# A change to a kernel

A Trainium2 kernel in raw Bass. Each change is traced through the code before it is run; then its result is given, and at the end why.

## The inputs

From the reference program:

~~~python
kernel_name = 'mk_gnn_ffn_d1_gnn_r8_d37eb0'
~~~

The reference program's inputs, by name, type and shape:

~~~text
x: float32 [6250, 256]
src: int32 [100000]
dst: int32 [100000]
L0_gnn_W1: float32 [512, 256]
L0_gnn_g1: float32 [512]
L0_gnn_b1: float32 [512]
L0_gnn_W2: float32 [256, 512]
L0_gnn_g2: float32 [256]
L0_gnn_b2: float32 [256]
L0_ffn_W1: float32 [256, 1024]
L0_ffn_b1: float32 [1024]
L0_ffn_Wg: float32 [1024, 8]
L0_ffn_bg: float32 [8]
L0_ffn_Wd: float32 [8, 1024, 256]
L0_ffn_bd: float32 [8, 256]
~~~

## The kernel

This version passes the check below. Parts that the changes do not touch are left out, as marked.

~~~python
from contextlib import ExitStack
import concourse.bass as bass
from concourse import mybir
F32, F16, I32, F32R = mybir.dt.float32, mybir.dt.float16, mybir.dt.int32, mybir.dt.float32r
I16, U8 = mybir.dt.int16, mybir.dt.uint8
ACT = mybir.ActivationFunctionType
ALU = mybir.AluOpType
AX = mybir.AxisListType
P = 128
N, C, IC, HID, NEXP, NE = 6250, 256, 512, 1024, 8, 100000
EPS = 1e-5
NT = -(-N // P)
NP_ = NT * P
LAST = N - (NT - 1) * P
KC, KI, KH = C // P, IC // P, HID // P
WIN = 5
NW = N // WIN
SB = 250
NSB = N // SB
KEYS = WIN * NT
DENSE = (28, 30)
LAG = (3, 1)
NADJ = max(DENSE)
NG = NT - DENSE[0]
NBUILT = NT - NADJ
HALF = 64
WJ = -(-HALF // WIN)
WP = NADJ * P // HALF
WB = P // HALF * WJ
GPB = WB // 2
OHR = 6
TPG = 17
SLOTS = TPG * P
PARTS = (6, 6, 5)
PT = len(PARTS)
BT = max(PARTS)
GR = 6
AHEAD = 14
GOR = 4
XT = 16
ITEMS = NT + -(-NE // (XT * P))
NTE = -(-NE // P)
ROW = 8
NROWS = 12784
EPAD = 800 * P
FAR = 8191
EW = 1024
EROWS = EPAD // EW
FULL = NE // EW // 32 * 32
assert N <= FAR and FULL + 1 == NE // EW and NE % EW
T1SCALE = 2048.0
XSCALE = 2048.0
HR = 4
XITEMS = -(-NT // 2)
W1ITEMS = KC * HID // 512
WDITEMS = NEXP * KH // 2
NABS = KH * NEXP // 2
NITEM = NABS + XITEMS + W1ITEMS + WDITEMS
RAWR, PARTR = 4, 3
def gnn_ffn_kernel(nc, x, src, dst, w1t, g1, b1, w2t, g2, b2, fw1, fb1, fwg, fbg, fwd, fbd, out, upto=99):
    with ExitStack() as ctx:
        m = Names()
        m.sem = lambda name: ctx.enter_context(nc.semaphore(name))
        early = ctx.enter_context(ExitStack())
        m.early = []
        def short_sem(name):
            m.early.append(early.enter_context(nc.semaphore(name)))
            return m.early[-1]
        m.short_sem = short_sem
        middle = ctx.enter_context(ExitStack())
        m.middle = []
        def middle_sem(name):
            m.middle.append(middle.enter_context(nc.semaphore(name)))
            return m.middle[-1]
        m.middle_sem = middle_sem
        base = 16512
        def at(name, off, shape, dt):
            return nc.alloc_sbuf_tensor_at(name, shape, dt, offset=base + off)
        R1, R2, R3, R4, R5 = 0, 52224, 102400, 152576, 177664
        END = 229368 - base
        m.at = at
        m.r1, m.r2, m.r3, m.r4, m.r5 = R1, R2, R3, R4, R5
        m.x = at("x_sb", R2, [P, NT, C], F32)
        m.table1 = at("table1", R1, [P, NT, 2 * C], F16)
        m.table2 = at("table2", R2, [P, NT, 2 * C], F16)
        m.agg1 = at("agg1", R2, [P, KC, NP_], F32)
        m.agg2 = at("agg2", R1, [P, KC, NP_], F32)
        m.adj = at("adj", R3, [P, 3, P, NT], F16)
        m.grows = at("grows", R3 + 37632, [P, GR, BT, 2 * C], F16)
        m.tmp_g = at("tmp_g", R1 + 50176, [P, 2, C], F32)
        m.xrows = at("xrows", R3 + 37632, [P, XT, 2 * C], F16)
        m.oh_x = at("oh_x", R3 + 54016, [P, XT, P], F16)
        m.wd_at, m.rows_at = R1, R1 + 4 * NEXP * KH * C
        m.ff_at = m.rows_at + 50784
        m.ring_at = m.ff_at + 36864
        assert m.ring_at + 24576 <= R5 + 2 * WJ * WP * 4
        m.rows = at("rows", m.rows_at, [P, NT, RW], F32)
        m.w1 = at("fw1_parts", m.ff_at, [P, W1ITEMS, 2, 512], F16)
        m.h01 = at("h01", R1, [P, 2, NP_], F32)
        m.h23 = at("h23", R3, [P, 2, NP_], F32)
        m.end = END
        take = Place(m, R5)
        def small(name, shape, dt):
            return take(name, [P, *shape], dt)
        m.keyrem = small("keyrem", [2, WJ, WP], F32)
        m.gsrc = small("gsrc", [NG, TPG], I32)
        m.gloc = small("gloc", [NG, TPG], F32)
        m.id32 = small("id32", [P], F32)
        m.id16 = small("id16", [P], F16)
        m.iota_r = small("iota_r", [P], F16)
        m.iota_k = small("iota_k", [KEYS + 1], F16)
        m.ones = small("ones", [P], F32)
        m.disP = small("disP", [NT], F32)
        m.disA = small("disA", [NT], F32)
        m.dis2 = small("dis2", [NT], F32)
        m.mean = small("mean", [NT], F32)
        m.rstd = small("rstd", [NT], F32)
        m.levels = small("levels", [1], I32)
        m.bstart = small("bstart", [NT + 1], F32)
        m.bn_g1 = small("bn_g1", [KI], F32)
        m.bn_b1 = small("bn_b1", [KI], F32)
        m.bn_g2 = small("bn_g2", [KC], F32)
        m.bn_b2 = small("bn_b2", [KC], F32)
        m.aff_a1 = small("aff_a1", [KI], F32)
        m.aff_b1 = small("aff_b1", [KI], F32)
        m.scale2 = small("scale2", [1], F32)
        m.sc_col = small("sc_col", [8], F32)
        m.alpha = small("alpha", [KH], F32)
        m.beta = small("beta", [KH], F32)
        m.inv_g = small("inv_g", [1], F32)
        m.w1_scale = small("w1_scale", [1], F32)
        m.unscale = small("unscale", [1], F32)
        m.b1f = small("b1f", [KH], F32)
        m.gsum, m.bsum, m.hsum = small("gsum", [KH], F32), small("bsum", [KH], F32), small("hsum", [1], F32)
        spare = Place(m, R3 + 37632 + GR * BT * 4 * C)
        m.asum, m.pw_asum, m.pw_rb = spare("asum", [P, NABS], F32), spare("pw_asum", [P, KH], F32), spare("pw_rb", [P, KH], F32)
        m.pw_prod, m.pw_inv = spare("pw_prod", [P, KH], F32), spare("pw_inv", [P, KH], F32)
        m.pw_low, m.pw_one = spare("pw_low", [P, 1], F32), spare("pw_one", [1, 2], F32)
        assert spare.next <= R5
        m.reg_base = small("reg_base", [NEXP], F32)
        m.tile_row = small("tile_row", [64], I32)
        m.tile_exp = small("tile_exp", [64], I32)
        m.stats1 = small("stats1", [KI, NSB, 6], F32)
        m.stats2 = m.at("stats2", R5 + take.next - R5 - KI * NSB * 24, [P, KC, NT, 6], F32)
        m.work = take.next
        m.ps = ctx.enter_context(nc.psum_tensor("ps", [P, 8, 512], F32))
        m.src_pad = nc.dram_tensor("src_pad", [EPAD], I32, kind="Internal").ap()
        m.dst_pad = nc.dram_tensor("dst_pad", [EPAD], I32, kind="Internal").ap()
        m.packed = nc.dram_tensor("packed", [EPAD], I32, kind="Internal").ap()
        m.edge_rows = nc.dram_tensor("edge_rows", [NROWS, P], I32, kind="Internal").ap()
        m.xn_dram = nc.dram_tensor("xn_dram", [NP_, 2 * C], F16, kind="Internal").ap()
        m.w1_dram = nc.dram_tensor("w1_dram", [W1ITEMS, P, 2 * 512], F16, kind="Internal").ap()
        m.wd_dram = nc.dram_tensor("wd_dram", [WDITEMS, P, 2 * 512], F16, kind="Internal").ap()
        m.table_dram = nc.dram_tensor("table_dram", [NP_, 2 * C], F16, kind="Internal").ap()
        m.adj_dram = nc.dram_tensor("adj_dram", [NADJ, P, P, NT], F16, kind="Internal").ap()
        m.sorted_rows = nc.dram_tensor("sorted_rows", [(NEXP + 1) * REG, RW], F32, kind="Internal").ap()
        m.prob_dram = nc.dram_tensor("prob_dram", [NP_, 1], F32, kind="Internal").ap()
        m.s_chain, m.chained = m.sem("chain"), 0
        args = Names()
        args.x, args.src, args.dst, args.out = x, src, dst, out
        args.w1t, args.g1, args.b1, args.w2t, args.g2, args.b2 = w1t, g1, b1, w2t, g2, b2
        args.fw1, args.fb1, args.fwg, args.fbg, args.fwd, args.fbd = fw1, fb1, fwg, fbg, fwd, fbd
        m.agg = aggregate_tensors(m)
        m.w1_raw, m.s_w1raw = at("w1_raw", R3, [P, KC, IC], F32), m.middle_sem("d_raw")
        lead = prepare(nc, m, args)
        if upto < 2: return m
        aggregate(nc, m, args, 0, m.table1, m.agg1, m.disA, lead)
        if upto < 3: return m
        linear(nc, m, args)
        early.close()
        middle.close()
        if upto < 4: return m
        aggregate(nc, m, args, 1, m.table2, m.agg2, m.disP)
        if upto < 5: return m
        m.gw = gate_weights(m)
        finish_gnn(nc, m, args)
        if upto < 6: return m
        ffn(nc, m, args)
        return m
class Names:
    pass
class Place:
    def __init__(self, m, start):
# ... lines 184 to 200 left out
        last = dve.scalar_tensor_tensor(y, t, 1.5, y, ALU.add, ALU.mult)
# ... lines 202 to 206 left out
def prepare(nc, m, a):
# ... lines 208 to 216 left out
    at = lambda name, off, shape, dt: m.at(name, off, shape, dt)
    dst_i, src_i = at("dst_i", m.r1, [HP, EW], I32), at("src_i", m.r1 + 4096, [HP, EW], I32)
    words, low_i = at("words", m.r1 + 8192, [HP, EW], I32), at("low_i", m.r1 + 12288, [HP, EW], I32)
    oh_l, oh_h = at("oh_l", m.r1 + 16384, [HP, NH, P], F16), at("oh_h", m.r1 + 18432, [HP, NH, NT], F16)
    below = at("below", m.r1 + 19232, [HP, NH, NT], F16)
    near = at("near", m.r3 + 12544, [P, NT, P], I32)
    take = Place(m, m.r3 + 37632)
# ... lines 224 to 227 left out
    assert take.next <= m.r3 + 37632 + GR * BT * 4 * C
# ... lines 229 to 233 left out
    step, lastrow = take("step", [P, P], F32), take("lastrow", [1, P], F32)
# ... lines 235 to 264 left out
    def sync(sp):
# ... lines 266 to 277 left out
        sp.dma_start(m.edge_rows, bass.AP(m.packed.tensor, 0, [[ROW, NROWS], [1, P]])).then_inc(s_rows, 16)
# ... lines 279 to 322 left out
    def gpsimd(pool):
# ... lines 324 to 341 left out
        def gather(q):
            for i in range(*COUNTS[q]):
                pool.indirect_dma_start(near[:, i, :], None, m.packed.rearrange("(t p) -> t p", p=P),
                                        bass.IndirectOffsetOnAxis(ap=rowi[:, i:i + 1], axis=0)).then_inc(s_near[q], 16)
        for q in range(len(EARLY) + 1):
            gather(q)
        for mat in (m.id32, m.id16, step, lastrow):
# ... lines 349 to 357 left out
        for j in range(WJ):
            pool.indirect_dma_start(edges[:, j, :], None, m.edge_rows,
                                    bass.IndirectOffsetOnAxis(ap=wi8[:, j:j + 1], axis=0)).then_inc(s_edges, 16)
        for q in range(len(EARLY) + 1, len(COUNTS)):
            gather(q)
        pool.affine_select(out=step[:, :], in_=step[:, :], compare_op=ALU.not_equal, fill=-1.0,
# ... lines 364 to 371 left out
        pool.affine_select(out=step[:, :], in_=step[:, :], compare_op=ALU.not_equal, fill=1.0,
# ... lines 373 to 376 left out
        for c in range(NR):
            pool.indirect_dma_start(lrow[:, c, :], None, m.edge_rows,
                                    bass.IndirectOffsetOnAxis(ap=lidx[:, c:c + 1], axis=0)).then_inc(s_lrow, 16)
        pool.wait_ge(s_gsrc, 1)
        pool.wait_ge(s_out, 16 * len(STORES))
    def tensor(pe):
# ... lines 383 to 412 left out
        pe.matmul(m.ps[:, 3, 0:NT], step[:, :], first[:, 0:NT], start=True, stop=False)
# ... lines 414 to 431 left out
    def vector(dve):
# ... lines 433 to 446 left out
        dve.scalar_tensor_tensor(half_words[:, :, 0], src_i[:, :], 2.0, low_i[:, :], ALU.mult, ALU.subtract).then_inc(s_words, 1)
# ... lines 448 to 501 left out
        link(dve.tensor_tensor(keyw[:, :, :], halves_of(edges[:, :, :])[:, :, :, 1], w5[:, :].unsqueeze(2).to_broadcast([WP, WJ, P]), ALU.subtract))
# ... lines 503 to 529 left out
        for i in range(NT):
            if i == LISTS:
                dve.wait_ge(s_lrow, 16 * NR)
                for c in range(NR):
                    dve.tensor_scalar(lloc[:, c, :], halves_of(lrow[:, :, :])[:, c, :, 1], gcol[:, c:c + 1], None, ALU.subtract)
# ... lines 535 to 540 left out
            dve.scalar_tensor_tensor(m.table1[:, i, C:], m.x[:, i, :], scale[:, i:i + 1], m.table1[:, i, :C],
                                     ALU.mult, ALU.subtract).then_inc(s_lo, 1)
# ... lines 543 to 568 left out
    order, at, extra = [], [], list(range(NBUILT, NG))
# ... lines 570 to 576 left out
def groups_of(step):
    if step < 0:
        return range(0)
    return range(min(GPB + AHEAD * step, GPB * NADJ), min(GPB + AHEAD * (step + 1), GPB * NADJ))
# ... lines 581 to 599 left out
    a.at, a.at_i, a.blk_i = take("x_at", [P, 1], F32), take("x_at_i", [1, 1], I32), take("x_blk_i", [1, 1], I32)
# ... lines 601 to 621 left out
def convert(m, a, args):
# ... lines 623 to 697 left out
    def low(dve, n):
# ... lines 699 to 702 left out
        if what == "x":
            k = min(2, NT - 2 * i)
            out = parts(n)[:, 0:512 * k].rearrange("p (t h c) -> p t h c", h=2, c=C)
            last = dve.tensor_tensor(out[:, :, 1, :], raw(n)[:, 0:C * k].rearrange("p (t c) -> p t c", c=C), out[:, :, 0, :], ALU.subtract)
        elif what == "w1":
            last = dve.scalar_tensor_tensor(parts(n)[:, 512:], raw(n), m.w1_scale[:, 0:1], parts(n)[:, 0:512], ALU.mult, ALU.subtract)
        else:
            k = i % (KH // 2)
            for t in range(2):
                last = dve.scalar_tensor_tensor(parts(n)[:, 512 + t * C:512 + (t + 1) * C], raw(n)[:, t * C:(t + 1) * C],
                                                m.alpha[:, 2 * k + t:2 * k + t + 1], parts(n)[:, t * C:(t + 1) * C], ALU.mult, ALU.subtract)
# ... lines 714 to 734 left out
        last = dve.tensor_scalar(a.oh_k[:, n % OHR, i, :], m.iota_k[:, :], m.keyrem[:, 0, j, w:w + 1], None, ALU.is_equal)
# ... lines 736 to 741 left out
    at = 0
    for i in range(2):
        keys = window(2 * g + i)[2] * NT
        last = pe.matmul(m.ps[:, n % 3, at:at + keys], a.oh_r[:, n % OHR, i, :], a.oh_k[:, n % OHR, i, 0:keys],
                         start=True, stop=True)
# ... lines 747 to 763 left out
def aggregate(nc, m, args, second, table, agg, dis, lead=None):
# ... lines 765 to 783 left out
    def again(eng, before, each, after=None):
# ... lines 785 to 851 left out
    def v_again(dve):
        def before():
# ... lines 854 to 865 left out
            link(dve.tensor_tensor(a.cnt[:, :], m.bstart[:, 1:NT + 1], m.bstart[:, 0:NT], ALU.subtract))
# ... lines 867 to 876 left out
            link(dve.tensor_tensor(a.first[:, :], a.end[:, 0, :], a.cnt[:, :], ALU.subtract))
            link(dve.scalar_tensor_tensor(a.first[:, :], a.first[:, :], -float(XT * P), m.bstart[:, 0:NT], ALU.mult, ALU.add))
            link(dve.tensor_copy(a.sel[:, :], a.first[:, :]))
        def each(it):
# ... lines 881 to 902 left out
            link(dve.tensor_scalar(a.loc[:, :], a.dst[:, :], a.base[:, 0:1], None, ALU.subtract), 17)
# ... lines 904 to 911 left out
            for h in range(KC):
                cols = bass.ds(b * P, P)
                link(dve.tensor_tensor(agg[:, h, cols], agg[:, h, cols], m.ps[:, 7, h * P:(h + 1) * P], ALU.add), 20 + h)
# ... lines 915 to 979 left out
    def t_again(pe):
        def each(it):
# ... lines 982 to 986 left out
            pe.matmul(m.ps[:, 3, :], a.idl[:, :], table[:, bass.ds(b, 1), :].rearrange("p a c -> p (a c)"), start=True, stop=False)
# ... lines 988 to 1026 left out
    def p_main(pool):
# ... lines 1028 to 1030 left out
        for n in range(nbat):
# ... lines 1032 to 1034 left out
            for j in range(PARTS[part]):
                pool.indirect_dma_start(m.grows[:, n % GR, j, :], None, m.table_dram,
                                        bass.IndirectOffsetOnAxis(ap=m.gsrc[:, g, part * BT + j:part * BT + j + 1], axis=0)
                                        ).then_inc(a.s_gat[n % GR], 16)
    def p_again(pool):
        def each(it):
            pool.wait_ge(a.x_idx, it * 32 + 32)
            pool.sem_inc(a.x_seen, 1)
            for j in range(XT):
                pool.indirect_dma_start(m.xrows[:, j, :], None, m.table_dram,
                                        bass.IndirectOffsetOnAxis(ap=a.src[:, j:j + 1], axis=0)).then_inc(a.x_gat, 16)
# ... lines 1046 to 1054 left out
                    for n in range(RAWR):
                        cv_load(sp, n)
                for n in items(k - 1):
                    cv_store(sp, n)
                    if n + RAWR < NITEM:
                        cv_load(sp, n + RAWR)
            for q in range(PARTR):
                sp.wait_ge(a.s_put[q], 16 * len(range(q, NITEM - NABS, PARTR)))
        else:
            for q in range(NADJ):
                sp.wait_ge(a.s_loop, q + 1)
                sp.dma_start(m.adj_dram[ORDER[q] - NBUILT, :, :, :], m.adj[:, q % 3, :, :]).then_inc(a.s_kept[q % 3], 16)
            for q in range(3):
                sp.wait_ge(a.s_kept[q], 16 * len(range(q, NADJ, 3)))
                if q == 0:
                    sp.wait_ge(a.s_dense, 1 + max(i for i in range(nd) if PLACE[i] % 3 == 0))
                    sp.dma_start(m.w1_raw[:, :, :], args.w1t.rearrange("(k p) f -> p k f", p=P)).then_inc(m.s_w1raw, 16)
    def s_again(sp):
        def each(it):
            sp.wait_ge(a.x_at, it + 1)
            sp.sem_inc(a.x_seen, 1)
            at = sp.value_load(a.at_i[0:1, 0:1], min_val=0, max_val=NE)
            for to, pad in ((a.src, m.src_pad), (a.dst, m.dst_pad)):
                sp.dma_start(to[:, :], pad[bass.ds(at, XT * P)].rearrange("(p j) -> p j", j=XT)).then_inc(a.x_idx, 16)
        again(sp, lambda: None, each)
    with nc.Block() as block:
        @block.vector
        def _(dve):
            if lead:
                lead.vector(dve)
            v_main(dve)
            v_again(dve)
        @block.tensor
        def _(pe):
            if lead:
                lead.tensor(pe)
            t_main(pe)
            t_again(pe)
        @block.scalar
        def _(act):
            if lead:
                lead.scalar(act)
            a_main(act)
        @block.gpsimd
        def _(pool):
            if lead:
                lead.gpsimd(pool)
            p_main(pool)
            p_again(pool)
        @block.sync
        def _(sp):
            if lead:
                lead.sync(sp)
            s_main(sp)
            s_again(sp)
def chain_on(m, dve):
    def link(ins):
        m.chained += 1
        ins.then_inc(m.s_chain, 1)
        dve.wait_ge(m.s_chain, m.chained)
    return link
def linear(nc, m, a):
    take = Place(m, m.work)
    w_hi, w_lo = take("w1_hi", [P, KC, IC], F32R), take("w1_lo", [P, KC, IC], F32R)
    u_hi, u_lo = take("u_hi", [P, 2, KC, SB], F32R), take("u_lo", [P, 2, KC, SB], F32R)
    mv, ve, mh = take("n1_mv", [P, KI, 2], F32), take("n1_ve", [P, KI], F32), take("n1_mh", [P, KI], F32)
    rs, tmp = take("n1_rs", [P, KI], F32), take("n1_tmp", [P, KI], F32)
    bnd, babs = take("n1_bnd", [P, KI], F32), take("n1_babs", [P, KI], F32)
    one = take("n1_one", [1, 4], F32)
    raw, raw2 = m.w1_raw, m.at("w2_raw", m.r5, [P, KI, C], F32)
    take = Place(m, m.r4)
    w2_hi, w2_lo = take("w2_hi", [P, KI, C], F32R), take("w2_lo", [P, KI, C], F32R)
    h_hi, h_lo = take("h_hi", [P, HR, KI, P], F32R), take("h_lo", [P, HR, KI, P], F32R)
    assert take.next <= m.r5
    wabs = m.at("w2_abs", m.r4 + 8192, [P, KI, C], F32)
    S = m.middle_sem
    s_raw, s_whi, s_wlo = m.s_w1raw, S("d_whi"), S("d_wlo")
    s_uhi, s_ulo, s_mm, s_h = S("d_uhi"), S("d_ulo"), S("d_mm"), S("d_h")
    s_raw2, s_w2hi, s_w2lo, s_wabs, s_bnd = S("e_raw"), S("e_whi"), S("e_wlo"), S("e_wabs"), S("e_bnd")
    s_ve, s_mh, s_rs, s_aff = S("e_ve"), S("e_mh"), S("e_rs"), S("e_aff")
    s_bp, s_sc, s_scB = S("e_bp"), S("e_sc"), S("e_scB")
# ... lines 1136 to 1141 stand in the diff
    def walk1(eng, step):
        for n in range(3):
            step(n, n % 2, n)
        with eng.Fori(1, (NSB - 3) // 2) as k:
            step(2 * k + 1, 1, None)
            step(2 * k + 2, 0, None)
        for n in range(NSB - 2, NSB):
# ... lines 1149 to 1160 stand in the diff
            sp.dma_start(raw2[:, :, :], a.w2t.rearrange("(k p) c -> p k c", p=P)).then_inc(s_raw2, 16)
            for t0, t1 in STORES:
                sp.wait_ge(s_tlo, t1 + 4)
                store_table(sp, m, m.table2, t0, t1, s_out)
                if t1 * P >= NP_ // 2 > t0 * P:
                    for k in range(2):
                        sp.dma_start(m.adj[:, back_slot(k), :, :], m.adj_dram[k, :, :, :]).then_inc(m.agg.s_back[back_slot(k)], 16)
            sp.wait_ge(s_out, 16 * len(STORES))
        @block.gpsimd
        def _(pool):
            pool.memset(mh[:, :], -0.5).then_inc(s_mh, 1)
            pool.wait_ge(s_raw2, 16)
            pool.tensor_copy(w2_hi[:, :, :], raw2[:, :, :]).then_inc(s_w2hi, 1)
            pool.wait_ge(s_w2hi, 1)
            pool.tensor_tensor(w2_lo[:, :, :], raw2[:, :, :], w2_hi[:, :, :].bitcast(F32), ALU.subtract).then_inc(s_w2lo, 1)
            for sem in m.early:
                pool.sem_clear(sem)
# ... lines 1178 to 1191 stand in the diff
            link = chain_on(m, dve)
            for h in h_of:
                dve.memset(h[:, :, N:NP_], 0.0)
            def w_low(q):
                f0, f1 = HALVES[q]
                dve.wait_ge(s_whi, q + 1)
                dve.tensor_tensor(w_lo[:, :, f0:f1], raw[:, :, f0:f1], w_hi[:, :, f0:f1].bitcast(F32), ALU.subtract).then_inc(s_wlo, 1)
            def low(s, par):
                dve.wait_ge(s_uhi, s + 1)
                dve.tensor_tensor(u_lo[:, par, :, :], m.agg1[:, :, cols1(s)], u_hi[:, par, :, :].bitcast(F32),
                                  ALU.subtract).then_inc(s_ulo, 1)
            def stats(s):
                dve.wait_ge(s_h, 2 * s + (2 + 4))
                for f in range(KI):
                    last = dve.bn_stats(m.stats1[:, f, bass.ds(s, 1), :].rearrange("p a b -> p (a b)"), h_of[f // 2][:, f % 2, cols1(s)])
                return last
            def step1(s, par, n):
                if n is None or n + 1 < NSB:
                    low(s + 1, 1 - par)
                if n is None or n >= 1:
                    stats(s - 1)
            w_low(0)
            low(0, 0)
            w_low(1)
            link(dve.scalar_tensor_tensor(babs[:, :], m.bn_b1[:, :], -1.0, m.bn_b1[:, :], ALU.mult, ALU.max))
            link(dve.scalar_tensor_tensor(bnd[:, :], m.bn_g1[:, :], -1.0, m.bn_g1[:, :], ALU.mult, ALU.max))
            dve.scalar_tensor_tensor(bnd[:, :], bnd[:, :], float(N) ** 0.5 + 1.0, babs[:, :], ALU.mult, ALU.add).then_inc(s_bnd, 1)
            walk1(dve, step1)
            link(stats(NSB - 1))
            for f in range(KI):
                last = dve.bn_aggr(mv[:, f, :], m.stats1[:, f, :, :].rearrange("p a b -> p (a b)"))
            link(last)
            dve.tensor_scalar(ve[:, :], mv[:, :, 1], EPS, None, ALU.add).then_inc(s_ve, 1)
            dve.wait_ge(s_bp, 1)
            link(dve.tensor_reduce(one[:, 0:1], m.ps[:1, 4, 0:C], AX.X, ALU.max))
            dve.wait_ge(s_rs, 1)
            link(dve.tensor_tensor(m.aff_a1[:, :], m.bn_g1[:, :], rs[:, :], ALU.mult))
            link(dve.tensor_tensor(tmp[:, :], mv[:, :, 0], m.aff_a1[:, :], ALU.mult))
            dve.tensor_tensor(m.aff_b1[:, :], m.bn_b1[:, :], tmp[:, :], ALU.subtract).then_inc(s_aff, 1)
            link(dve.tensor_scalar(one[:, 1:2], one[:, 0:1], 1e-6, 1.0 / 32768.0, ALU.max, ALU.mult))
            link(dve.reciprocal(one[:, 2:3], one[:, 1:2]))
            dve.tensor_scalar(one[:, 3:4].bitcast(I32), one[:, 2:3].bitcast(I32), 0x7F800000, None, ALU.bitwise_and).then_inc(s_sc, 1)
            dve.wait_ge(s_scB, 1)
# ... lines 1235 to 1260 stand in the diff
        def _(act):
            act.sem_inc(s_h, 4)
            act.wait_ge(s_raw, 16)
            def w_high(q):
                f0, f1 = HALVES[q]
                act.activation(w_hi[:, :, f0:f1], raw[:, :, f0:f1], ACT.Copy).then_inc(s_whi, 1)
            def high(s, par):
                act.wait_ge(s_mm, 2 * s + 2)
                act.activation(u_hi[:, par, :, :], m.agg1[:, :, cols1(s)], ACT.Copy).then_inc(s_uhi, 1)
            def evacuate(s, par):
                for q in range(2):
                    act.wait_ge(s_mm, 2 * s + (q + 1 + 4))
                    act.activation(h_of[q][:, :, cols1(s)], m.ps[:, 4 * par + 2 * q:4 * par + 2 * q + 2, 0:SB], ACT.Copy).then_inc(s_h, 1)
            def step1(s, par, n):
                if n is None or n + 1 < NSB:
                    high(s + 1, 1 - par)
                if n == 2:
                    act.wait_ge(s_raw2, 16)
                    act.activation(wabs[:, :, :], raw2[:, :, :], ACT.Abs).then_inc(s_wabs, 1)
                if n is None or n >= 1:
                    evacuate(s - 1, 1 - par)
            w_high(0)
            high(0, 0)
# ... lines 1284 to 1305 stand in the diff
        def _(pe):
            pe.sem_inc(s_mm, 4)
            pe.wait_ge(s_wlo, 1)
            def step1(s, par, n):
                pe.wait_ge(s_ulo, s + 1)
                for q in range(2):
                    if q == 1 and n == 0:
                        pe.wait_ge(s_wlo, 2)
                    pe.wait_ge(s_h, 2 * s + (q + 1))
                    for f in (2 * q, 2 * q + 1):
                        for t, (w, u) in enumerate(((w_hi, u_hi), (w_lo, u_hi), (w_hi, u_lo))):
                            for k in range(KC):
                                last = pe.matmul(m.ps[:, 4 * par + f, 0:SB], w[:, k, f * P:(f + 1) * P], u[:, par, k, :],
                                                 start=t == 0 and k == 0, stop=t == 2 and k == KC - 1)
                    last.then_inc(s_mm, 1)
            walk1(pe, step1)
            pe.wait_ge(s_h, 2 * (NSB - 1) + 4)
            pe.wait_ge(s_bnd, 1)
            pe.wait_ge(s_wabs, 1)
            for k in range(KI):
                last = pe.matmul(m.ps[:1, 4, 0:C], bnd[:, k:k + 1], wabs[:, k, :], start=k == 0, stop=k == KI - 1)
            last.then_inc(s_bp, 1)
            pe.wait_ge(s_sc, 1)
# ... lines 1329 to 1335 stand in the diff
                    for f in range(KI):
                        last = pe.matmul(m.ps[:, q, 0:C], h[:, q, f, :], w[:, f, :],
                                         start=k == 0 and f == 0, stop=k == 2 and f == KI - 1)
                last.then_inc(s_mm2, 1)
            walk2(pe, step2)
def finish_gnn(nc, m, a):
    RT, GT = 12, 4
    RG = RT // GT
    xr = m.at("x_ring", m.ring_at, [P, RT, C], F32)
    xnr = m.at("xn_ring", m.ring_at + RT * C * 4, [P, RT, 2 * C], F16)
    take = Place(m, m.work)
    mv2 = take("mv2", [P, KC, 2], F32)
    e2, ve2, mh, rs2 = take("e2", [P, 1], F32), take("ve2", [P, KC], F32), take("mh2", [P, NT], F32), take("rs2", [P, KC], F32)
    a2, b2, tmp = take("a2", [P, KC], F32), take("b2c", [P, KC], F32), take("tmp2", [P, KC], F32)
    st3, mv3 = take("st3", [P, NT, 6], F32), take("mv3", [P, NT, 2], F32)
    ve3, rs3, shift3 = take("ve3", [P, NT], F32), take("rs3", [P, NT], F32), take("shift3", [P, NT], F32)
    S = m.sem
    s_ve, s_mh, s_rs, s_aff, s_v, s_sum = (S("g_" + n) for n in ("ve", "mh", "rs", "aff", "v", "sum"))
    s_h, s_x1, s_ve3, s_rs3, s_shift3, s_wg = (S("g_" + n) for n in ("h", "x1", "ve3", "rs3", "shift3", "wg"))
    s_in = [S(f"g_in{q}") for q in range(RG)]
    pairs = [(2 * g, min(2, NT - 2 * g)) for g in range(-(-NT // 2))]
    groups = [(GT * q, min(GT, NT - GT * q)) for q in range(-(-NT // GT))]
    done = [-(-(t0 + k) // 2) for t0, k in groups]
    gw = m.gw
    with nc.Block() as block:
        @block.sync
        def _(sp):
            def load(q):
                t0, k = groups[q]
                at = t0 % RT
                if t0 + k < NT:
                    sp.dma_start(xr[:, at:at + k, :], a.x[t0 * P:(t0 + k) * P, :].rearrange("(t p) c -> p t c", p=P)).then_inc(s_in[q % RG], 16)
                else:
                    sp.dma_start(xr[:LAST, at, :], a.x[t0 * P:N, :]).then_inc(s_in[q % RG], 16)
                sp.dma_start(xnr[:, at:at + k, :], m.xn_dram[t0 * P:(t0 + k) * P, :].rearrange("(t p) c -> p t c", p=P)).then_inc(s_in[q % RG], 16)
            for q in range(RG):
                load(q)
            for q in range(len(groups) - RG):
                sp.wait_ge(s_x1, done[q])
                load(q + RG)
                if q == 3:
                    sp.dma_start(gw.wg_raw[:, :, :], a.fwg.rearrange("(k p) e -> p k e", p=P)).then_inc(gw.s_par, 16)
                    sp.dma_start(gw.bg[:, :], bass.AP(a.fbg.tensor, 0, [[0, P], [1, NEXP]])).then_inc(gw.s_par, 16)
            sp.dma_start(m.w1[:, :, :, :].rearrange("p n h c -> p n (h c)"), m.w1_dram.rearrange("n p f -> p n f")).then_inc(gw.s_w1, 16)
            sp.wait_ge(gw.s_w1, 16)
        @block.gpsimd
        def _(pool):
            pool.memset(mh[:, :], -0.5).then_inc(s_mh, 1)
            pool.wait_ge(s_mh, 1)
            pool.wait_ge(s_ve, 1)
            pool.tensor_tensor(rs2[:, :], ve2[:, :], mh[:, :KC], ALU.pow).then_inc(s_rs, 1)
            for q, (t0, k) in enumerate(groups):
                t = slice(t0, t0 + k)
                pool.wait_ge(s_ve3, q + 1)
                pool.tensor_tensor(rs3[:, t], ve3[:, t], mh[:, t], ALU.pow).then_inc(s_rs3, 1)
        @block.vector
        def _(dve):
            link = chain_on(m, dve)
            link(dve.tensor_tensor(e2[:, :], m.scale2[:, :], m.scale2[:, :], ALU.mult))
            for h in range(KC):
                last = dve.bn_aggr(mv2[:, h, :], m.stats2[:, h, :, :].rearrange("p a b -> p (a b)"))
            link(last)
            dve.scalar_tensor_tensor(ve2[:, :], e2[:, 0:1].to_broadcast([P, KC]), EPS, mv2[:, :, 1], ALU.mult, ALU.add).then_inc(s_ve, 1)
            dve.wait_ge(s_rs, 1)
            link(dve.tensor_tensor(a2[:, :], m.bn_g2[:, :], rs2[:, :], ALU.mult))
            link(dve.tensor_tensor(tmp[:, :], mv2[:, :, 0], a2[:, :], ALU.mult))
            dve.tensor_tensor(b2[:, :], m.bn_b2[:, :], tmp[:, :], ALU.subtract).then_inc(s_aff, 1)
            def residual(g):
                t0, k = pairs[g]
                q = t0 // GT
                at = t0 % RT
                dve.wait_ge(s_in[q % RG], 32 * (q // RG + 1))
                dve.wait_ge(s_h, g + 1)
                dve.scalar_tensor_tensor(m.rows[:, t0:t0 + k, 0:C], m.ps[:, g % 4, 0:k * C].rearrange("p (t c) -> p t c", c=C), 0.0,
                                         xr[:, at:at + k, :], ALU.max, ALU.add).then_inc(s_x1, 1)
            def stats(g):
                t0, k = pairs[g]
                q = t0 // GT
                dve.wait_ge(s_x1, g + 1)
                for i in range(t0, t0 + k):
# ... lines 1416 to 1443 left out
            dve.tensor_tensor(gw.wg[:, :, NEXP:], gw.wg_raw[:, :, :], gw.wg[:, :, 0:NEXP], ALU.subtract).then_inc(s_wg, 1)
# ... lines 1445 to 1483 left out
def ffn_bounds(m, a):
    raw = m.at("w1f_abs", m.r1 + 20480, [P, KC, HID], F32)
    take = Place(m, m.r1 + 28672)
# ... lines 1487 to 1555 left out
def ffn(nc, m, a):
# ... lines 1557 to 1560 left out
    m.h_hi, m.h_lo = take("h16_hi", [P, 2, KH, 2 * P], F16), take("h16_lo", [P, 2, KH, 2 * P], F16)
# ... lines 1562 to 1568 left out
def hidden_semaphores(m, tag):
# ... lines 1570 to 1578 left out
    u.split = m.sem(f"{tag}_split")
# ... lines 1580 to 1584 left out
def dve_ahead(dve, u):
    dve.sem_inc(u.xt, 1)
    dve.sem_inc(u.split, KH)
# ... lines 1588 to 1599 left out
        half, at = divmod(h * P, 512)
# ... lines 1601 to 1613 left out
def act_hidden(act, m, u, i, par, ntile, nxt):
    n = ntile * P
    i = i + u.first
    def high(h):
# ... lines 1618 to 1620 left out
        act.activation(m.h_hi[:, par, h, 0:n], m.hf[:, h, 0:n], ACT.Copy, scale=m.beta[:, h:h + 1]).then_inc(u.hi, 1)
    for h in range(KH):
        act.wait_ge(u.up, i * KH + (h + 1 + 2 * KH))
        act.wait_ge(u.split, i * KH + (h + 1))
# ... lines 1625 to 1633 left out
def dve_xt(dve, m, u, i, par, ntile):
    i = i + u.first
    dve.wait_ge(u.xthi, i + 1)
    dve.tensor_tensor(m.xt_lo[:, par, :, 0:ntile * P],
                      m.ps[:, TBANK, :].rearrange("p (k n) -> p k n", k=KC)[:, :, 0:ntile * P],
                      m.xt_hi[:, par, :, 0:ntile * P], ALU.subtract).then_inc(u.xt, 1)
def dve_hidden(dve, m, u, i, par, ntile, nxt, between={}):
# ... lines 1641 to 1643 left out
    for h in range(KH):
        if h in DVE_HIGH:
            dve.wait_ge(u.gelu, i * KH + (h + 1 + UB))
            dve.tensor_scalar(m.h_hi[:, par, h, 0:n], m.hf[:, h, 0:n], m.beta[:, h:h + 1], None, ALU.mult).then_inc(u.own, 1)
# ... lines 1648 to 1651 left out
        dve.scalar_tensor_tensor(m.h_lo[:, par, h, 0:n], m.hf[:, h, 0:n], m.beta[:, h:h + 1], m.h_hi[:, par, h, 0:n],
                                 ALU.mult, ALU.subtract).then_inc(u.split, 1)
# ... lines 1654 to 1659 left out
assert MAXT * P >= N + NEXP * (P - 1) - P + 1 and REG >= NP_ + P
# ... lines 1661 to 1669 left out
def gate(nc, m, a):
# ... lines 1671 to 1702 left out
    def steps(eng, step):
        for i in range(4):
            step(eng, i, i % 2, i)
        with eng.Fori(2, NPAIR // 2 - 1) as k:
            step(eng, 2 * k, 0, None)
            step(eng, 2 * k + 1, 1, None)
        for i in range(NPAIR - 2, NPAIR + 1):
            step(eng, i, i % 2, i)
    with nc.Block() as block:
        @block.sync
        def _(sp):
# ... lines 1714 to 1717 left out
            sp.dma_start(m.bd[:, :, :].rearrange("p e c -> p (e c)"), bass.AP(a.fbd.tensor, 0, [[0, P], [1, NEXP * C]])).then_inc(m.s_bd, 16)
# ... lines 1719 to 1721 left out
            for e in range(NEXP):
                at = sp.value_load(padi[0:1, e:e + 1], min_val=e * REG, max_val=e * REG + NP_)
                sp.dma_start(m.sorted_rows[bass.ds(at, P), :], prow[:, :]).then_inc(s_padded, 16)
# ... lines 1725 to 1728 left out
        def _(pool):
# ... lines 1730 to 1745 left out
            for i in range(NPAIR + 1 + LATE):
# ... lines 1747 to 1751 left out
                if i >= LATE:
                    pool.wait_ge(s_slot, i - LATE + 1)
                    for t in range(2 * (i - LATE), 2 * (i - LATE) + tiles(i - LATE)):
                        n = P if t < NT - 1 else LAST
                        pool.indirect_dma_start(m.sorted_rows, bass.IndirectOffsetOnAxis(ap=slot[:n, t:t + 1], axis=0),
# ... lines 1757 to 1759 left out
        def _(pe):
            pe_ahead(pe, u)
            pe.wait_ge(s_const, 8)
            def logits(pe, i, par, ntile):
                pe.wait_ge(u.split, i * KH + 2 * KH)
                pe.wait_ge(s_lgfree, i + 1)
                for j in range(ntile):
                    for n, h in enumerate((m.h_hi, m.h_lo)):
# ... lines 1768 to 1771 left out
            def ranks(pe, i, par, ntile, n):
                pe.wait_ge(s_oh, i + 1)
                if n is None or n > 3:
# ... lines 1775 to 1785 left out
            def step(pe, i, par, n):
                nxt = 0 if n == NPAIR else 1 if n == NPAIR - 1 else 2
                between = {}
                if nxt:
                    between[1] = lambda: transpose(i + 1, 1 - par, nxt)
                if n is None or n >= 3:
                    between[4] = lambda: ranks(pe, i - 3, 1 - par, 2, n)
                pe_hidden(pe, m, u, i, par, 1 if n == NPAIR else 2, between)
                if n is None or n >= 1:
                    logits(pe, i - 1, 1 - par, 2)
            transpose(0, 0, 2)
            steps(pe, step)
# ... lines 1798 to 1803 left out
        def _(act):
            act.sem_inc(u.gelu, UB)
            act_xt(act, m, u, 0, 0, 2)
            def step(act, i, par, n):
                nxt = 0 if n == NPAIR else 1 if n == NPAIR - 1 else 2
                act_hidden(act, m, u, i, par, 1 if n == NPAIR else 2, nxt)
            steps(act, step)
# ... lines 1811 to 1813 left out
        def _(dve):
# ... lines 1815 to 1819 left out
            def choose(dve, i, par, ntile):
# ... lines 1821 to 1830 left out
                lk(dve.tensor_tensor(l, l, mx[:, t].unsqueeze(2).to_broadcast([P, ntile, NEXP]), ALU.subtract), 4)
                dve.sem_inc(s_lgfree, 1)
                dve.tensor_copy(lg[:, bass.ds(2 * i, ntile), :], l)
# ... lines 1834 to 1839 left out
            def place(dve, i, par, ntile):
# ... lines 1841 to 1850 left out
                dve.tensor_copy(slot[:, bass.ds(2 * i, ntile)], slotf[:, t]).then_inc(s_slot, 1)
            def step(dve, i, par, n):
                nxt = 0 if n == NPAIR else 1 if n == NPAIR - 1 else 2
                between = {}
                if n is None or n >= 4:
                    between[0] = lambda: place(dve, i - 4, par, 2)
                if n is None or n >= 2:
                    between[3] = lambda: choose(dve, i - 2, par, 2)
                dve_hidden(dve, m, u, i, par, 1 if n == NPAIR else 2, nxt, between)
            dve_xt(dve, m, u, 0, 0, 2)
            steps(dve, step)
# ... lines 1862 to 1866 left out
            link(dve.tensor_tensor(nt[:, :], run[0:1, :], m.reg_base[0:1, :], ALU.subtract))
# ... lines 1868 to 1881 left out
            link(dve.tensor_tensor(tr_[:, :], tv[:, :], tr_[:, :], ALU.subtract))
# ... lines 1883 to 1893 left out
def experts(nc, m, a):
# ... lines 1895 to 1912 left out
    with nc.Block() as block:
        @block.sync
        def _(sp):
            def load(i, q):
                for j in range(2):
                    at = sp.value_load(m.tile_row[0:1, bass.ds(2 * i + j, 1)], min_val=0, max_val=NEXP * REG)
                    sp.dma_start(r[:, q, j, :], m.sorted_rows[bass.ds(at, P), :]).then_inc(s_row[q], 16)
# ... lines 1920 to 1926 left out
        def _(pool):
            pool.wait_ge(m.s_prob, 16)
            for i in range(NPAIR + 1):
# ... lines 1930 to 1933 left out
                if i < NPAIR:
                    pool.wait_ge(s_row[q], 32 * (i // RB4 + 1))
                    for j in range(2):
                        token = bass.IndirectOffsetOnAxis(ap=r[:, q, j, C:C + 1].bitcast(I32), axis=0)
                        pool.indirect_dma_start(pr[:, par, j, :], None, m.prob_dram, token).then_inc(s_gx[par], 16)
                if i >= 1:
                    pool.wait_ge(s_out, i + 2)
                    for j in range(2):
                        pool.indirect_dma_start(a.out, bass.IndirectOffsetOnAxis(ap=r[:, (i - 1) % RB4, j, C:C + 1].bitcast(I32), axis=0),
# ... lines 1943 to 1946 left out
        def _(pe):
# ... lines 1948 to 1950 left out
            def down(pe, i, par):
                for j in range(2):
                    e = pe.value_load(m.tile_exp[0:1, bass.ds(2 * i + j, 1)], min_val=0, max_val=NEXP - 1)
                    if j == 0:
                        pe.wait_ge(u.split, KH * i + KH * (u.first + 2))
                    pe.wait_ge(s_y, 2 * i + (j + 1))
                    for k in range(KH):
                        w_hi = m.wd[:, bass.ds(e, 1), k // 2, 0, k % 2, :].rearrange("p a c -> p (a c)")
                        w_lo = m.wd[:, bass.ds(e, 1), k // 2, 1, k % 2, :].rearrange("p a c -> p (a c)")
                        for q, (h, w) in enumerate(((m.h_hi, w_hi), (m.h_hi, w_lo), (m.h_lo, w_hi))):
# ... lines 1961 to 1963 left out
            def step(i, q, k):
                par = q % 2
                pe_hidden(pe, m, u, i, par, 2, {1: lambda: transpose(i + 1, 1 - par, (q + 1) % RB4, k * 32 + 32 * (1 + (q + 1) // RB4))})
                down(pe, i - 1, 1 - par)
# ... lines 1968 to 1970 left out
            with pe.Fori(0, (NPAIR - 2) // RB4) as k:
                for q in range(1, RB4 + 1):
                    step(k * RB4 + q, q, k)
            last = (NPAIR - 2) // RB4
            for q in range(1, NPAIR - 1 - last * RB4):
                step(last * RB4 + q, q, last)
# ... lines 1977 to 1999 left out
        def _(dve):
# ... lines 2001 to 2003 left out
            def results(i, par, k):
                e = [dve.value_load(m.tile_exp[0:1, bass.ds(2 * i + j, 1)], min_val=0, max_val=NEXP - 1) for j in range(2)]
# ... lines 2006 to 2008 left out
                for j in range(2):
                    dve.scalar_tensor_tensor(y[:, par, j, :], m.ps[:, DB + j, 0:C], m.inv_g[:, 0:1],
                                             bd[:, bass.ds(e[j], 1), :].rearrange("p a c -> p (a c)"), ALU.mult, ALU.add).then_inc(s_y, 1)
# ... lines 2012 to 2046 left out
~~~

## The check

Each version is built for the chip and then run in the instruction-level simulator with its race detector on. The run must end, and the outputs must be finite and agree with the reference within bounds. A version can fail by a data race, a semaphore race, a deadlock, NaN or inf, wrong values, a read of memory that it has not written, or a refusal by the build. The simulator fills memory that was never written with NaN and refuses most reads of bytes that still belong to an earlier tile.

## Change 1, to the kernel above

~~~diff
--- before.py
+++ after.py
@@ -1136,6 +1136,8 @@
     s_r, s_hhi, s_split, s_mm2 = S("f_r"), S("f_hhi"), S("f_split"), S("f_mm")
     s_thi, s_tlo, s_out = S("f_thi"), S("f_tlo"), S("f_out")
     h_of = (m.h01, m.h23)
+    h_all = m.at("h_all", m.r1, [P, 2, (m.r3 - m.r1) // 4], F32)[:, :, 0:2 * NP_].rearrange("p a (b n) -> p a b n", b=2)
+    four = lambda h, q: h[:, q, :, :].rearrange("p (a b) n -> p a b n", b=2)
     HALVES = [(q * IC // 2, (q + 1) * IC // 2) for q in range(2)]
     STORES = [(t, t + 7) for t in range(0, NT - 7, 7)] + [(NT - 7, NT - 3), (NT - 3, NT)]
     cols1 = lambda s: bass.ds(s * SB, SB)
@@ -1149,12 +1151,12 @@
             step(n, n % 2, n)
     def walk2(eng, step):
         for n in range(HR):
-            step(n, n, n // 2, n)
+            step(n, n, 0, n)
         with eng.Fori(1, NT // HR - 1) as k:
             for q in range(HR):
-                step(HR * k + q, q, 2 * k + q // 2, None)
+                step(HR * k + q, q, k, None)
         for n in range(NT // HR * HR - HR, NT):
-            step(n, n % HR, n // 2, n)
+            step(n, n % HR, n // HR, n)
     with nc.Block() as block:
         @block.sync
         def _(sp):
@@ -1178,14 +1180,13 @@
             pool.wait_ge(s_mh, 1)
             pool.wait_ge(s_ve, 1)
             pool.tensor_tensor(rs[:, :], ve[:, :], mh[:, :], ALU.pow).then_inc(s_rs, 1)
-            def step(i, q, pair, n):
-                cols = bass.ds(i * P, P)
-                pool.wait_ge(s_r, pair + 1)
+            def step(i, q, k, n):
                 if n is None or n >= HR:
+                    pool.wait_ge(s_r, k + 2)
                     pool.wait_ge(s_mm2, i + (1 + 2 - HR))
-                for f in range(2):
-                    last = pool.tensor_copy(h_hi[:, q, 2 * f:2 * f + 2, :], h_of[f][:, :, cols])
-                last.then_inc(s_hhi, 1)
+                else:
+                    pool.wait_ge(s_r, n // 2 + 1)
+                pool.tensor_copy(four(h_hi, q), h_all[:, :, :, bass.ds(i * P, P)]).then_inc(s_hhi, 1)
             walk2(pool, step)
         @block.vector
         def _(dve):
@@ -1235,26 +1236,22 @@
             link(dve.tensor_copy(m.scale2[:, :], m.ps[:, 5, 0:1]))
             link(dve.tensor_scalar(m.dis2[:, :], m.disP[:, :], m.scale2[:, 0:1], None, ALU.mult))
             dve.sem_inc(s_tlo, 4)
-            def split(i, q, pair, n):
-                cols = bass.ds(i * P, P)
+            def split(i, q, n):
                 if n is None or n >= HR:
                     dve.wait_ge(s_mm2, i + (1 + 2 - HR))
                 dve.wait_ge(s_hhi, i + 1)
-                for f in range(2):
-                    last = dve.tensor_tensor(h_lo[:, q, 2 * f:2 * f + 2, :], h_of[f][:, :, cols],
-                                             h_hi[:, q, 2 * f:2 * f + 2, :].bitcast(F32), ALU.subtract)
-                last.then_inc(s_split, 1)
+                dve.tensor_tensor(four(h_lo, q), h_all[:, :, :, bass.ds(i * P, P)], four(h_hi, q).bitcast(F32), ALU.subtract).then_inc(s_split, 1)
             def table_low(i, bank):
                 dve.wait_ge(s_thi, i + 1)
                 dve.scalar_tensor_tensor(m.table2[:, bass.ds(i, 1), C:].rearrange("p a c -> p (a c)"), m.ps[:, bank, 0:C],
                                          m.dis2[:, bass.ds(i, 1)], m.table2[:, bass.ds(i, 1), :C].rearrange("p a c -> p (a c)"),
                                          ALU.mult, ALU.subtract).then_inc(s_tlo, 1)
-            def step2(i, q, pair, n):
+            def step2(i, q, k, n):
                 if n is None or n + 1 < NT:
-                    split(i + 1, (q + 1) % HR, pair, None if n is None else n + 1)
+                    split(i + 1, (q + 1) % HR, None if n is None else n + 1)
                 if n is None or n >= 1:
                     table_low(i - 1, (q - 1) % HR)
-            split(0, 0, 0, 0)
+            split(0, 0, 0)
             walk2(dve, step2)
             table_low(NT - 1, (NT - 1) % HR)
         @block.scalar
@@ -1284,22 +1281,25 @@
             w_high(1)
             walk1(act, step1)
             evacuate(NSB - 1, 0)
-            def relu(pair, width):
-                for f in range(KI):
-                    h = h_of[f // 2][:, f % 2, bass.ds(pair * 2 * P, width)]
+            def relu(t, width, fs):
+                for f in fs:
+                    h = h_of[f // 2][:, f % 2, bass.ds(t * P, width)]
                     last = act.activation(h, h, ACT.Relu, bias=m.aff_b1[:, f:f + 1], scale=m.aff_a1[:, f:f + 1])
-                last.then_inc(s_r, 1)
+                return last
             def table_high(i, bank):
                 act.wait_ge(s_mm2, i + (1 + 2))
                 act.activation(m.table2[:, bass.ds(i, 1), :C].rearrange("p a c -> p (a c)"), m.ps[:, bank, 0:C], ACT.Copy,
                                scale=m.dis2[:, bass.ds(i, 1)]).then_inc(s_thi, 1)
-            def step2(i, q, pair, n):
-                if q % 2 == 0 and (n is None or n + 2 < NT):
-                    relu(pair + 1, 2 * P if n is None or n + 3 < NT else P)
+            def step2(i, q, k, n):
+                if q < 2 and (n is None or n - q + HR < NT):
+                    last = relu(i + (HR - q), P * (HR if n is None else min(HR, NT - (n - q + HR))), (2 * q, 2 * q + 1))
+                    if q == 1:
+                        last.then_inc(s_r, 1)
                 if n is None or n >= 1:
                     table_high(i - 1, (q - 1) % HR)
             act.wait_ge(s_aff, 1)
-            relu(0, 2 * P)
+            for t in (0, 2):
+                relu(t, 2 * P, range(KI)).then_inc(s_r, 1)
             walk2(act, step2)
             table_high(NT - 1, (NT - 1) % HR)
         @block.tensor
@@ -1329,7 +1329,7 @@
             pe.matmul(m.ps[:, 5, 0:1], m.ones[0:1, :], one[0:1, 3:4], start=True, stop=True).then_inc(s_scB, 1)
             pe.sem_inc(s_mm2, 2)
             pe.wait_ge(s_w2lo, 1)
-            def step2(i, q, pair, n):
+            def step2(i, q, k, n):
                 pe.wait_ge(s_split, i + 1)
                 pe.wait_ge(s_tlo, i + 1)
                 for k, (h, w) in enumerate(((h_hi, w2_hi), (h_hi, w2_lo), (h_lo, w2_hi))):
~~~

### Trace

1. The hunks, in diff order.
 - Hunk 1 adds `h_all`, a second name over the bytes from `m.r1`, and `four`, which views one `h_hi`/`h_lo` slot as [P,2,2,P].
 - Hunk 2 changes `walk2`'s third argument from a pair index to a group-of-four index.
 - Hunk 3 gives the pool new `s_r` thresholds and replaces two copies with one, reading `h_all` and writing `h_hi`.
 - Hunk 4 replaces two DVE subtractions with one, on `h_all`, `h_hi` and `h_lo`.
 - Hunk 5 makes ACT's relu work on four tiles, two channel chunks per step, with one `s_r` increment per group.
 - Hunk 6 only renames the PE step's parameter.

2. Does `h_all` cover the right bytes? `(m.r3 - m.r1) // 4` = 102400/4 = 25600 elements, so the tensor takes 2*102400 = 204800 bytes. It ends at 16512 + 204800 = 221312, below 229368. NP_ = 49*128 = 6272, so the slice `0:2 * NP_` keeps 12544 elements per half. After the rearrange, element (a,b,n) lies at byte a*102400 + b*25088 + 4n. `h01` is [P,2,6272] at R1 = 0, so its row b starts at 25088b. `h23` is at R3 = 102400 with the same rows. The addresses agree, and f = 2a+b matches `h_of[f // 2][:, f % 2, ...]`. The gap between the halves, which holds `table2` at 52224..102400, is not in the sliced view.

3. Who writes those bytes before the new reads? The `evacuate` calls write columns 0..6249 through `h01`/`h23`, the DVE memset writes 6250..6271, and relu rewrites them in place. The storage is the same under another name. Ordering therefore rests on semaphores, which step 6 checks.

4. Are the operands legal? The pool copy and the DVE subtraction now have three free dims: (2, step 25600), (2, step 6272), (128, step 1). The Trainium skill describes the tensor_tensor layout as three 3-D patterns, with partitions held separately from the step/count pairs, so three free dims fit. It also says a step is a 16-bit field, with 32768 failing at code generation; 25600 is below that. The partition is dim 0 with one row step. On `h_hi`, `four` splits dim KI=4 into 2 by 2 with steps 256 and 128 elements. `bitcast(F32)` on F32R keeps the element size. GpSimd touches only SBUF. `h_hi` is still written as F32R from an F32 source and `h_lo` still by a subtraction, so dtypes have not moved.

5. Index runs. NT = 49 and HR = 4. The head is n = 0..3 with k = 0. `Fori(1, 11)` gives k = 1..10 and i = 4..43. The tail is n = 44..48 with n // HR = 11,11,11,11,12. No tile is missed, since 10 is the last k just as `walk1`'s bounds need an exclusive end (3..22, then 23, 24).

6. `s_r` counting. Before the walk, `for t in (0, 2)` gives s_r = 1 with tiles 0–1 and 2 with tiles 2–3. Step 0 (q=0) runs relu on t = 0+4 = 4, width 128*min(4,45) = 512, fs (0,1). Step 1 (q=1) runs t = 1+3 = 4, fs (2,3), and increments to 3. Middle: k=5, i=20 and 21 both give t=24, and s_r becomes 2+6 = 8. The loop's last group has i=40, 41, t=44, columns 5632..6143, s_r = 13. Tail: n=44 has 48 < 49, t=48, width 128*min(4,1) = 128; n=45 does the same for fs (2,3), s_r = 14. n=48 has 52 < 49 false. The largest column is 6271, in bounds.
 Pool side: n=0,1 wait for 1 and n=2,3 for 2. Tiles 4–7 wait k+2 = 3, tiles 24–27 wait 8, tiles 44–47 wait 13, tile 48 waits 14. Every threshold equals the group's own increment, and none exceeds the total.

7. Does one increment cover all four chunks when chunks 0 and 1 were issued a whole step earlier? All are ACT instructions, and the Trainium skill states that ScalarE's queue is strict FIFO. The table_high between them is on the same engine. The incrementing activation is the last of the four, as it was in the old group. So a pool copy waiting for k+2 is behind them all.

8. Could the later relu placement deadlock? Group k finishes in ACT step 4k-3, before that step's table_high. ACT must first clear `table_high(4k-5)`, from step 4k-4, which waits `s_mm2` for PE tile 4k-5, in group k-1. PE also needs `s_tlo >= i + 1` for that tile; with the initial 4 that means `table_low` through tile 4k-9. DVE issues split(4k) in step 4k-1, after table_low(4k-3), and that one needs table_high(4k-3) from ACT step 4k-2. All of these precede tile 4k. For k=1: step 0 has only relu, step 1 finishes relu on tiles 4–7, and its table_high(0) needs tile 0, covered by the prologue. At the end, group 12 is issued at n=44,45, while tile 48 is consumed at n=48. No cycle appears.

9. Slot reuse. The pool keeps `s_mm2 >= i - 1` for n ≥ 4: PE's initial 2 plus one per tile makes that tile i-4 done, the previous user of slot q. PE waited for `s_split`, so DVE's read of that `h_hi` slot is also finished. In `step2` the DVE passes n+1 to `split`, so n=3 gives n=4 and takes the wait. The pool's waits all still precede the copy.

10. Does wider relu collide with the reload of `m.adj`, which shares R3? That DMA follows the store with t1=28 (3584 ≥ 3136 > 2688), after `s_tlo >= 32`, so tiles 0–27 are finished. `back_slot` is left out. The `adj` slots are 12544 bytes, exactly half a row of `h23`; first-half slots hold columns below 3136, tiles up to 24. Relu only works further ahead, at columns beyond those, and no earlier column is touched later than before. The combined reads of tile i≥28 name the same columns as the two old reads.

11. Relu overwriting data still read by `bn_stats`: `link(stats(NSB - 1))` precedes `s_aff`, which ACT awaits before its first relu. The PE change leaves its body alone, since its inner `for k` rebinds the name.

12. Forecast: the riskiest new access is the single copy through `h_all` of all four chunks of a tile, with relu split over two ACT steps. `pool.wait_ge(s_r, k + 2)`, met only by the q == 1 increment, closes it. The 25600-element step remains within the field. The remaining doubt is how the builder treats the large overlapping alias. A pass is expected.

Verdict before the run: it passes the check (chance of passing: 88 in 100).

### Result

The version read memory that it had not written, or went out of bounds.

~~~text
RuntimeError: Attempt to read data for sbuf tensor h_all_10011 (id: 164) accessed memory that's potentially conflicting with
  - h01_61 (line 78, 
~~~

## Trying a fix

The message, cut after `line 78, `, refuses a read made through `h_all` because the bytes are held by `h01`. In the failing version `evacuate`, the DVE memset of columns 6250 to 6271 and `relu` all write through `h_of`, that is `m.h01` and `m.h23`. The first reader under the new name is the pool copy from `h_all`, after `s_r` reaches 1. The addresses agree, but the simulator holds written bytes under the tensor that wrote them, and nothing was ever written as `h_all`. The added `h_all` line and its two readers set this off; `m.h23` would fail in the same way. A repair has to give writers and readers one tensor. Turning `h_of` into the two halves of `h_all` moves every printed access at once and keeps the merged copy and subtraction.

~~~diff
--- before.py
+++ after.py
@@ -1136,6 +1136,6 @@
     s_r, s_hhi, s_split, s_mm2 = S("f_r"), S("f_hhi"), S("f_split"), S("f_mm")
     s_thi, s_tlo, s_out = S("f_thi"), S("f_tlo"), S("f_out")
-    h_of = (m.h01, m.h23)
     h_all = m.at("h_all", m.r1, [P, 2, (m.r3 - m.r1) // 4], F32)[:, :, 0:2 * NP_].rearrange("p a (b n) -> p a b n", b=2)
+    h_of = tuple(h_all[:, q, :, :] for q in range(2))
     four = lambda h, q: h[:, q, :, :].rearrange("p (a b) n -> p a b n", b=2)
     HALVES = [(q * IC // 2, (q + 1) * IC // 2) for q in range(2)]
~~~

The memset, `evacuate`, `bn_stats`, `relu`, the pool copy and the DVE subtraction then all name `h_all`, at unchanged addresses and under unchanged waits. The new risk is the gap at 52224 to 102400, where `agg1` and later `table2` live inside the extent of `h_all`: a check by extent rather than by byte would refuse those. The reload of `m.adj` beside live `h23` columns suggests checking by byte. A left-out user of `m.h01` is a smaller risk. Chance of passing: 82 in 100.

The patched version passed the check.

The pass bears out that writers and readers must share one tensor. By the code, addresses, instructions and waits stay as they were, so the patch only quiets the check while the program does the same as before; the patched version was not run on a chip. The merged copy and subtraction and the wider relu are kept, and no overlap is given up. The allocations of `m.h01` and `m.h23` stay, without a printed use. The try's reading of the `m.adj` reload leans on the left-out `back_slot`.

## Why change 1 failed

The deciding rule comes from the check's own text and the run: bytes belong to the tensor they were written through, and most reads under another tensor are refused, even at equal addresses. Before change 1, the writers and the readers both went through `h_of`, that is `m.h01` and `m.h23`, which protected these lines. On a chip the failing version would read the bytes relu wrote, so by the code only the checker objects; not run on a chip.

The trace in hindsight. Step 3 is where it failed: "The storage is the same under another name. Ordering therefore rests on semaphores". It had both names in hand and assumed that equal addresses suffice, while the check as printed refuses "most reads of bytes that still belong to an earlier tile". The code showed it: in the failing version `h_all` appears only as a source, and no printed line writes through it. Step 12 reduced the matter to a "remaining doubt" about the builder and still forecast a pass.

Step 8 places PE tile 4k-5 in group k-1; with tiles 4k to 4k+3 as group k, it lies in group k-2, so the tile is right, its group is wrong, and the conclusion of no cycle is not weakened. Step 10's choice of first-half slots leans on `back_slot`, which is not printed. The address and semaphore counts in steps 2 and 6 stand.

To carry over. When a change reads existing bytes through a newly allocated overlapping tensor, check that the writes go through that same tensor; matching addresses and correct semaphores do not satisfy a checker that tracks ownership by tensor.
